# A change to a kernel

A Trainium2 kernel in raw Bass. Each change is traced through the code before it is run; then its result is given, and at the end why.

## The inputs

From the reference program:

~~~python
kernel_name = 'mk_early_fusion_d1_tok_img1024_r4_3e199c'
~~~

The reference program's inputs, by name, type and shape:

~~~text
x: float32 [32, 3, 96, 96]
txt: float32 [32, 128, 256]
L0_tok_W_lin: float32 [256, 768]
L0_tok_b_lin: float32 [256]
L0_tok_class_token: float32 [1, 1, 256]
L0_tok_position_embeddings: float32 [1, 37, 256]
L0_attn_Wq: float32 [256, 256]
L0_attn_bq: float32 [256]
L0_attn_Wk: float32 [256, 256]
L0_attn_bk: float32 [256]
L0_attn_Wv: float32 [256, 256]
L0_attn_bv: float32 [256]
L0_attn_Wp: float32 [256, 256]
L0_attn_bp: float32 [256]
L0_ffn_norm_weight: float32 [256]
L0_ffn_router_w: float32 [8, 256]
L0_ffn_router_b: float32 [8]
L0_ffn_fc1_w: float32 [8, 1024, 256]
L0_ffn_fc1_b: float32 [8, 1024]
L0_ffn_fc2_w: float32 [8, 256, 1024]
L0_ffn_fc2_b: float32 [8, 256]
~~~

## The kernel

This version passes the check below. Parts that the changes do not touch are left out, as marked.

~~~python
from contextlib import ExitStack
import numpy as np
import concourse.bass as bass
from concourse import mybir
F32 = mybir.dt.float32
F32R = mybir.dt.float32r
BF16 = mybir.dt.bfloat16
U32 = mybir.dt.uint32
I32 = mybir.dt.int32
ALU = mybir.AluOpType
ACT = mybir.ActivationFunctionType
AX = mybir.AxisListType
B, CH, IMG, PATCH = 32, 3, 96, 16
NP = (IMG // PATCH) ** 2
F = CH * PATCH * PATCH
D = 256
NTXT = 128
T = 1 + NP + NTXT
NH, HD = 16, 16
HC = 128 // HD
STEP = 4
TPAD = 168
S = TPAD // STEP * (STEP - 1)
TE = T + 1
NE, FF = 8, 1024
NTOK = B * T
CAP = NTOK // NE
EPS = 1e-5
NEG = -1e30
MROW = 96
KF = F // 128
KD = D // 128
KFF = FF // 128
GB = 3
NG = -(-B // GB)
SEG = 128 // NE
SEGT = NTOK // SEG
A = 110
NA = CAP // A
NK = SEGT // A
NCOL = NK * NE * SEG
TPE = NK * SEG
NV = 5
HALF = CAP // 2
STEPS, UNROLL = 15, 3
SV_AT, TOK_AT = 4, 6
NPAIR = B // 2
RT = 3
NT = NPAIR * RT
HROWS = 112
# ... lines 51 to 53 left out
SMALL = 65
SK = 28
XP = ((0, 1), (1, 4), (4, NG))
# ... lines 57 to 59 left out
def _columns():
# ... lines 61 to 70 left out
    f32["slot_edges"] = np.broadcast_to(np.arange(NA + 1) * float(A), (128, NA + 1))
# ... lines 72 to 74 left out
    t = np.arange(T)
# ... lines 76 to 82 left out
    mt[:S, :, :T] = m.T[:, None, :]
    mt = mt.reshape(128, 2 * TE)
    bf["mask_keys"] = mt
    bf["iota"] = np.broadcast_to(np.arange(A), (128, A))
    k, _, s = np.meshgrid(np.arange(NK), np.arange(NE), np.arange(SEG), indexing="ij")
    bf["tile_no"] = np.broadcast_to((s * NK + k).reshape(1, NCOL), (128, NCOL))
    return f32, bf
def constants():
    out = []
    for cols, table, dt in zip(_columns(), (CF, CB), (np.dtype("float32"), np.dtype("bfloat16"))):
        at = 0
        for name, a in cols.items():
            table[name] = (at, at + a.shape[1])
# ... lines 96 to 102 stand in the diff
            return ctx.enter_context(nc.sbuf_tensor(name, shape, dt))
        def sem(name):
            return ctx.enter_context(nc.semaphore(name))
        xn_rows = nc.dram_tensor("xn_rows", (NTOK, D), F32, kind="Internal").ap()
        cf = sb("cf", [128, const_f.shape[1]])
        cb = sb("cb", [128, const_b.shape[1]], BF16)
        def kf(name):
            return cf[:, CF[name][0]:CF[name][1]]
        def kb(name):
# ... lines 112 to 121 stand in the diff
        mv, mv2 = sb("mv", [128, RT, 2]), sb("mv2", [128, RT, 2])
        vv, vv2 = sb("vv", [128, RT]), sb("vv2", [128, RT])
        rs, rs2 = sb("rs", [128, RT]), sb("rs2", [128, RT])
        L = sb("L", [128, NT, NE])
        tk = sb("tk", [128, 16])
        tku = sb("tku", [128, 10], U32)
        H = sb("H", [128, NT * D])
# ... lines 129 to 142 left out
        ONEB = cut(H, TPE, A, dt=BF16)
        W1 = cut(H, 2, KD, FF)
        W2 = cut(H, 2, KFF, D)
        R_ARENA = sb("r_arena", [128, 8520])
# ... lines 147 to 150 left out
        PT = cut(R_ARENA, 4, 4, T)
# ... lines 152 to 157 left out
        yw = cut(R_ARENA, NA, D)
# ... lines 159 to 161 left out
        GT, EQ, CUM, SEL, POS = [cut(R_ARENA, SEGT) for _ in range(5)]
# ... lines 163 to 170 left out
        a_t = cut(R_ARENA, TPE)
        b_t = cut(R_ARENA, TPE, dt=BF16)
        at[0] = 4 * 4 * T + 2 * KD * PAIR + KD * T + 3 * RT * D + KD * PAIR
        VAL = cut(R_ARENA, NCOL, NV + 1, dt=BF16)
        slotv = cut(R_ARENA, 2, NV, NA)
        tokf = cut(R_ARENA, 2, NA)
        tok_w = cut(R_ARENA, 2, NA)
        tok = tok_w.bitcast(I32)
        wslot = cut(R_ARENA, 2, NA)
        with ExitStack() as early:
# ... lines 181 to 190 left out
            q_hi, q_lo = sb1("q_hi", [128, 2, KD, TE], F32R), sb1("q_lo", [128, 2, KD, TE], F32R)
            k_hi, k_lo = sb1("k_hi", [128, 2, KD, S], F32R), sb1("k_lo", [128, 2, KD, S], F32R)
            minus_s = sb1("minus_s", [2, HC, 2, S])
            mT = sb1("mT", [128, 2, TE], F32R)
            mx = sb1("mx", [128, 2, NH])
            xn1 = sb1("xn1", [128, RT, D])
# ... lines 197 to 205 stand in the diff
        hT_hi, hT_lo = sb("hT_hi", [128, KFF, CAP], F32R), sb("hT_lo", [128, KFF, CAP], F32R)
        ps_all = ctx.enter_context(nc.psum_tensor("ps_all", [128, 8, 512], F32))
        def bank(i):
            return ps_all[:, i, :]
        def v_rows(i, w, j):
            return V[:, i].rearrange("p w x -> p (w x)")[:, w * 272 - 16 * w + j * 32:w * 272 - 16 * w + j * 32 + 32]
        x_in = [sem(f"x_in{i}") for i in range(3)]
        h_in = [sem(f"h_in{i}") for i in range(4)]
        wl_in, add_in, cf_in, cb_in, w_in, vec_in, row_in = [sem(n) for n in (
            "wl_in", "add_in", "cf_in", "cb_in", "w_in", "vec_in", "row_in")]
        addend_ready = sem("addend_ready")
        cls_moved = [sem(f"cls_moved{i}") for i in range(3)]
        moved = [sem(f"moved{i}") for i in range(NPAIR)]
        emb_mm, emb_ready = sem("emb_mm"), sem("emb_ready")
        bvB_ready, bpe_done, bpe_ready = sem("bvB_ready"), sem("bpe_done"), sem("bpe_ready")
        pinit_done, minus_in, minus_set = sem("pinit_done"), sem("minus_in"), sem("minus_set")
        ln1_chain, ln1_stats, rs1_chain, rs1_ready, xn1_ready = [sem(n) for n in (
            "ln1_chain", "ln1_stats", "rs1_chain", "rs1_ready", "xn1_ready")]
        ln2_chain, ln2_stats, rs2_chain, rs2_ready, xc_ready, xn2_ready = [sem(n) for n in (
            "ln2_chain", "ln2_stats", "rs2_chain", "rs2_ready", "xc_ready", "xn2_ready")]
        bp_added, t1_done, xnT_ready, q_done, q_ready, k_done, k_ready, v_done, v_ready = [sem(n) for n in (
            "bp_added", "t1_done", "xnT_ready", "q_done", "q_ready", "k_done", "k_ready", "v_done", "v_ready")]
        q_hi_ready, k_hi_ready, rows_done, max_ready, mt_done, mT_ready = [sem(n) for n in (
            "q_hi_ready", "k_hi_ready", "rows_done", "max_ready", "mt_done", "mT_ready")]
        st_done, exp_done, pv_done, rs_sum, yT_ready, proj_done, resid_ready = [sem(n) for n in (
            "st_done", "exp_done", "pv_done", "rs_sum", "yT_ready", "proj_done", "resid_ready")]
        t2_done, xn2T_ready, logit_done, logit_ready = [sem(n) for n in (
            "t2_done", "xn2T_ready", "logit_done", "logit_ready")]
        h_stored = sem("h_stored")
        qk_packed = [sem(f"qk_packed{i}") for i in range(3)]
        m_packed = [sem(f"m_packed{i}") for i in range(3)]
        passed = {eng: sem(f"passed_{n}") for n, eng in (("pool", nc.gpsimd), ("act", nc.scalar), ("dve", nc.vector),
                                                       ("pe", nc.tensor), ("sp", nc.sync))}
        xnK_ready = sem("xnK_ready")
        xn_stored = [sem("xn_stored0"), sem("xn_stored1")]
        sm_chain, sm_shift, sm_exp, probs_ready, pt_done, R_ready = [sem(n) for n in (
            "sm_chain", "sm_shift", "sm_exp", "probs_ready", "pt_done", "R_ready")]
        tk_chain, cnt_ready, tot_done = sem("tk_chain"), sem("cnt_ready"), sem("tot_done")
        sl_chain, cnt2_ready, off_done, slots_ready, st_t_done = [sem(n) for n in (
# ... lines 245 to 257 stand in the diff
        def apart(eng):
            eng.sem_inc(passed[eng], 1)
        block = ctx.enter_context(nc.Block())
        ROUNDS = range(-4, B + 2)
        @block.sync
        def _(sp):
            cols = [slice(a * GB * NP, min(B, z * GB) * NP) for a, z in XP]
            def load_x(i):
                sp.dma_start(xT_s[:, :, cols[i]], xT[:, :, cols[i]]).then_inc(x_in[i], 16)
            def load_h(i):
                a, z = HP[i]
                sp.dma_start(H4[0:HROWS, a:z], h0[:, a * RT:z * RT, :].rearrange("p (n r) d -> p n r d", r=RT))\
                  .then_inc(h_in[i], 16)
            def place_cls(a, z, i):
                sp.dma_start(H4[0:1, a:z, 0, :], cls_s[a:z, 0, :]).then_inc(cls_moved[i], 16)
                sp.dma_start(H4[T - A:T - A + 1, a:z, 1, :], cls_s[a:z, 0, :]).then_inc(cls_moved[i], 16)
            def move_embedded(m):
                g, j = divmod(m, GB)
                n, u = divmod(m, 2)
                p = 1 + u * (T - A)
                sp.wait_ge(emb_ready, g + 1)
                sp.dma_start(H4[p:p + NP, n, u, :], emb[j * NP:(j + 1) * NP, g, :]).then_inc(moved[n], 16)
            def pack(n):
                i, h = n % 3, n % 2
                if n >= 3:
                    sp.wait_ge(st_done, 4 * n - 8)
                else:
                    sp.wait_ge(pinit_done, (3, 5, 6)[n])
                sp.wait_ge(q_ready, n + 1)
                for row, src in enumerate((q_hi, q_hi, q_lo)):
                    sp.dma_start(Qp[32 * row:32 * row + 32, i, :, :].bitcast(F32), src[:, h, :, :].bitcast(F32)).then_inc(qk_packed[i], 16)
                sp.wait_ge(k_ready, n + 1)
# ... lines 290 to 293 left out
            def pack_max(n):
                sp.wait_ge(mT_ready, n + 1)
                sp.dma_start(Qp[MROW:MROW + 2, n % 3, :, :].bitcast(F32), mT[0:NH, n % 2, :].bitcast(F32))\
                  .then_inc(m_packed[n % 3], 16)
            def store_h(p):
                sp.wait_ge(resid_ready, RT * p + RT)
                rows = out.rearrange("b t d -> (b t) d").rearrange("(n r q) d -> n q r d", r=RT, q=A)
                sp.dma_start(rows[p], H4[0:A, p]).then_inc(h_stored, 16)
            def store_xn(p):
                sp.wait_ge(xn2_ready, RT * p + RT)
                rows = xn_rows.rearrange("(n r q) d -> n q r d", r=RT, q=A)
                sp.dma_start(rows[p], xn2[0:A, p % 2]).then_inc(xn_stored[p % 2], 16)
# ... lines 306 to 308 left out
            sp.wait_ge(addend_ready, 2)
            sp.wait_ge(h_in[0], 16)
# ... lines 311 to 316 left out
            sp.wait_ge(h_in[1], 16)
# ... lines 318 to 321 left out
            for b in ROUNDS:
# ... lines 323 to 325 left out
                if b == -1:
                    move_embedded(4)
                    move_embedded(5)
                    sp.wait_ge(h_in[2], 16)
                    sp.wait_ge(h_in[3], 16)
# ... lines 331 to 337 left out
                if 0 <= b + 1 < B:
                    pack_max(b + 1)
                if u == 1 and 0 <= n - 1 < NPAIR:
                    store_xn(n - 1)
            sp.wait_ge(h_stored, 16 * NPAIR)
# ... lines 343 to 350 stand in the diff
                sp.dma_start(W1[:, u, :, :], w1[e].rearrange("(k p) f -> p k f", p=128)).then_inc(w1_in[u], 16)
                sp.wait_ge(w2_split, KFF * e - KFF)
                apart(sp)
                sp.dma_start(W2[:, u, :, :], w2[e].rearrange("(k p) d -> p k d", p=128)).then_inc(w2_in[u], 16)
            with sp.Fori(1, NE // 2) as it:
                for u in range(2):
                    weights(2 * it + u, u)
            sp.wait_ge(scattered, 16 * NA * NE)
        @block.gpsimd
        def _(pool):
# ... lines 361 to 368 left out
            def rstd1(n):
                pool.wait_ge(ln1_stats, RT * n + RT)
                apart(pool)
                pool.tensor_scalar(vv[0:A, :], mv[0:A, :, 1], EPS, 1.0, ALU.add, ALU.mult).then_inc(rs1_chain, 1)
# ... lines 373 to 375 left out
            def add_bp(n):
# ... lines 377 to 381 left out
                for r in range(RT):
                    pool.tensor_tensor(H4[0:A, n, r, :], H4[0:A, n, r, :], bpe[0:A, :], ALU.add).then_inc(bp_added, 1)
# ... lines 384 to 437 left out
            pool.tensor_copy(vals[:, 0], kf("row")[0:A, 0:1].to_broadcast([A, NCOL])).then_inc(vals_ready, 1)
# ... lines 439 to 462 left out
            def scatter(e, u, again):
                for a in range(NA):
                    pool.wait_ge(y_ready, NA * e + a + 1)
                    apart(pool)
                    if again and a == 0:
                        pool.wait_ge(scattered, 16 * NA * e)
                        apart(pool)
                    pool.indirect_dma_start(rows_out, bass.IndirectOffsetOnAxis(tok[0:A, u, a:a + 1], 0),
                                            yw[0:A, a, :], None, bounds_check=NTOK - 1,
                                            compute_op=ALU.add).then_inc(scattered, 16)
            def regather(e, u):
                pool.wait_ge(xet_done, 4 * e)
# ... lines 475 to 486 left out
        def _(act):
            act.dma_start(wl_s[:, :, :], wl).then_inc(wl_in, 16)
            act.dma_start(add_s[0:GB * NP], addrows).then_inc(add_in, 16)
            act.dma_start(cls_s[:, :, :], clsrows).then_inc(add_in, 16)
            act.dma_start(cf[:, :], const_f).then_inc(cf_in, 16)
            act.dma_start(W_s[:, :, :, :], watt).then_inc(w_in, 16)
            act.dma_start(minus_s[:, :, :, :], minus).then_inc(minus_in, 16)
            act.dma_start(vec_s[:, :], vecs).then_inc(vec_in, 16)
            act.dma_start(row_s[:, :], rowv.rearrange("(o n) -> o n", o=1).to_broadcast([128, 2 * D + NE]))\
               .then_inc(row_in, 16)
            act.dma_start(cb[:, :], const_b).then_inc(cb_in, 16)
# ... lines 498 to 504 left out
            def copy_q(n):
# ... lines 506 to 508 left out
                for c in range(KD):
                    act.activation(q_hi[:, n % 2, c, :], bank(6)[:, c * TE:(c + 1) * TE], ACT.Identity,
                                   bias=bq_s[:, c:c + 1]).then_inc(q_hi_ready, 1)
            def copy_k(n):
                act.wait_ge(k_done, n + 1)
                for c in range(KD):
                    act.activation(k_hi[:, n % 2, c, :], bank(7)[:, c * S:(c + 1) * S], ACT.Identity,
                                   bias=bk_s[:, c:c + 1]).then_inc(k_hi_ready, 1)
# ... lines 517 to 542 left out
            for b in ROUNDS:
# ... lines 544 to 555 left out
                    exps(b, 2)
                if u == 1 and n + 2 < NPAIR:
                    copy_xnT(n + 2)
                if 0 <= b < B:
                    exps(b, 3)
                if u == 1 and 0 <= n - 1 < NPAIR:
# ... lines 562 to 569 stand in the diff
            def high_W1(e, u, seen):
                act.wait_ge(w1_in[u], seen)
                for k in range(KD):
                    act.activation(W1_hi[:, k, :], W1[:, u, k, :], ACT.Copy).then_inc(w1_hi_ready, 1)
            def gelus(e):
                for f in range(KFF):
                    for j in range(2):
# ... lines 577 to 607 stand in the diff
                n = min(GB, B - g * GB) * NP
                for i, (a, z) in enumerate(XP):
                    if g == a:
                        pe.wait_ge(x_in[i], 16)
                if g >= 4:
                    pe.wait_ge(emb_ready, g - 3)
                for k in range(KF):
                    mm = pe.matmul(bank(g % 4)[0:n, 0:D], xT_s[:, k, g * GB * NP:g * GB * NP + n], wl_s[:, k, :],
                                   start=(k == 0), stop=(k == KF - 1))
                mm.then_inc(emb_mm, 1)
            def transposes1(n, c, free):
# ... lines 619 to 622 left out
                for r in range(RT):
                    mm = pe.transpose(bank(7 - c)[:, r * A:(r + 1) * A], xn1[0:A, r, c * 128:(c + 1) * 128],
                                      ident[0:A, 0:A])
                mm.then_inc(t1_done, 1)
            def queries(n, free):
# ... lines 628 to 630 left out
                for c in range(KD):
                    for k in range(KD):
                        mm = pe.matmul(bank(6)[:, c * TE:(c + 1) * TE], W_q[:, k, c * 128:(c + 1) * 128],
                                       xnT[:, h, k, u * T:u * T + TE], start=(k == 0), stop=(k == KD - 1))
                mm.then_inc(q_done, 1)
            def keys(n, free):
# ... lines 637 to 639 left out
                for c in range(KD):
                    for k in range(KD):
                        mm = pe.matmul(bank(7)[:, c * S:(c + 1) * S], W_k[:, k, c * 128:(c + 1) * 128],
                                       xnK[:, h, k, u * S:(u + 1) * S], start=(k == 0), stop=(k == KD - 1))
                mm.then_inc(k_done, 1)
            def values(n):
# ... lines 646 to 648 left out
                for k in range(KD):
                    mm = pe.matmul(bank(6)[0:S, 0:D], xnK[:, h, k, u * S:(u + 1) * S], W_v[:, k, :],
                                   start=(k == 0), stop=(k == KD - 1))
                mm.then_inc(v_done, 1)
            def row_scores(n, i, free):
# ... lines 654 to 659 left out
                if i < 4:
                    rows, cols, pairs, at_row, mask = 128, S, range(2 * i, 2 * i + 2), BIG0, kb("mask_big")
                    masked = dst[0:rows, 0:4 * S].rearrange("p (h s) -> p h s", s=S)[:, :, SK:S]
                else:
                    rows, cols, pairs, at_row, mask = SMALL, SK, range(HC), 0, kb("mask_small")[0:SMALL]
# ... lines 665 to 667 left out
                for j, h in enumerate(pairs):
                    mm = pe.matmul(dst[0:rows, 2 * j * cols:2 * (j + 1) * cols].rearrange("p (w s) -> p w s", w=2),
                                   Qp[0:MROW, q, h, at_row:at_row + rows], Kp[0:MROW, q, h, :, 0:cols],
                                   start=False, stop=(j == len(pairs) - 1), skip_group_check=True)
                mm.then_inc(rows_done, 1)
            def max_transposes(n):
                pe.wait_ge(max_ready, 5 * n + 5)
                pe.transpose(bank(5)[0:NH, 0:SMALL], mx[0:SMALL, 1, :], ident[0:SMALL, 0:SMALL])
                pe.transpose(bank(5)[0:NH, BIG0:T], mx[:, 0, :], ident).then_inc(mt_done, 1)
            def key_scores(b, g):
# ... lines 678 to 685 left out
                for k in range(2):
                    dst = bank(k)
                    pe.matmul(dst[0:S, 0:2 * TE], ident_b[0:S, 0:S], kb("mask_keys")[0:S, :], start=True, stop=False)
                    for j in range(2):
                        h = 4 * (g // 2) + 2 * k + j
                        mm = pe.matmul(dst[0:S, j * TE:(j + 1) * TE], Kp[0:MROW + 2, q, h, g % 2, :],
                                       Qp[0:MROW + 2, q, h, :], start=False, stop=(j == 1))
                mm.then_inc(st_done, 1)
            def mix_values(b, c):
# ... lines 695 to 699 left out
                for w in range(2):
                    for part in range(2):
                        for j in range(4):
                            dst = bank(2 + c)[32 * j:32 * j + 32, part * T:(part + 1) * T]
                            lhs = v_rows(b % 3, w, 4 * c + j)[0:S] if part == 0 else ones_eo[0:S, w, :]
                            mm = pe.matmul(dst, lhs, PT[0:S, 2 * c + w, j, :], start=(w == 0 and part == 0),
                                           stop=(w == 1), skip_group_check=True)
                mm.then_inc(pv_done, 1)
            def project(p, r, free):
# ... lines 709 to 711 left out
                for k in range(KD):
                    mm = pe.matmul(bank(7 - r % 2)[0:A, 0:D], yT[:, p % 2, k, r * A:(r + 1) * A], W_p[:, k, :],
                                   start=(k == 0), stop=(k == KD - 1))
                mm.then_inc(proj_done, 1)
            def transposes2(p, c, free):
# ... lines 717 to 719 left out
                for r in range(RT):
                    mm = pe.transpose(bank(7 - c)[:, r * A:(r + 1) * A], xn2[0:A, p % 2, r, c * 128:(c + 1) * 128],
                                      ident[0:A, 0:A])
                mm.then_inc(t2_done, 1)
            def route(p):
                pe.wait_ge(xn2T_ready, 2 * p + 2)
                for r in range(RT):
                    for k in range(KD):
                        mm = pe.matmul(bank(7)[0:A, r * NE:(r + 1) * NE], xn2T[:, k, r * A:(r + 1) * A], rw_s[:, k, :],
                                       start=(k == 0), stop=(k == KD - 1))
                mm.then_inc(logit_done, 1)
# ... lines 731 to 744 left out
            def bias_through():
                pe.wait_ge(bvB_ready, 1)
                for k in range(KD):
                    mm = pe.matmul(bank(5)[0:A, 0:D], bvB[:, k, :], W_p[:, k, :], start=(k == 0), stop=(k == KD - 1))
# ... lines 749 to 834 left out
            for r in range(RT):
                mm = pe.transpose(bank(0)[:, r * A:(r + 1) * A], pr_t[0:A, r * 128:(r + 1) * 128], ident[0:A, 0:A])
            mm.then_inc(pt_done, 1)
            with pe.Fori(0, STEPS) as it:
                pe.wait_ge(cnt_ready, 3 * it + 3)
# ... lines 840 to 846 left out
            for k in range(NK):
                mm = pe.transpose(bank(5)[0:A, k * 128:(k + 1) * 128], POS[:, k * A:(k + 1) * A], ident)
            mm.then_inc(st_t_done, 1)
            def first_tokens():
                pe.wait_ge(oh_ready, NK + 1)
                for i in range(TPE):
                    mm = pe.matmul(bank(6)[0:A, 0:2 * NA], ONEB[0:A, i, :],
                                   RHS[0:A, i, 0:2, :].rearrange("p v a -> p (v a)"),
                                   start=(i == 0), stop=(i == TPE - 1))
                mm.then_inc(idx_done, 1)
            def first_weights():
                pe.wait_ge(ohw_ready, 1)
                for i in range(TPE):
                    mm = pe.matmul(bank(4)[0:A, 0:(NV - 2) * NA], ONEB[0:A, i, :],
                                   RHW[0:A, i, :, :].rearrange("p v a -> p (v a)"),
                                   start=(i == 0), stop=(i == TPE - 1))
                mm.then_inc(idxw_done, 1)
            def slot_values(e, again):
                pe.wait_ge(oh_ready, (NK + 1) * (e + 1))
                if again:
                    pe.wait_ge(xeT_ready, 4 * e)
                for i in range(TPE):
                    mm = pe.matmul(bank(6)[0:A, 0:NV * NA], ONEB[0:A, i, :],
                                   RHS[0:A, i, :, :].rearrange("p v a -> p (v a)"),
                                   start=(i == 0), stop=(i == TPE - 1))
                mm.then_inc(idx_done, 1)
            def expert_transposes(e, parts=range(4)):
                if 0 in parts:
                    pe.wait_ge(gathered, 16 * NA * (e + 1))
                for i in parts:
                    c, half = i // 2, i % 2
                    if i == 1:
                        pe.wait_ge(tok_ready, e + 1)
                    if i >= 2:
                        pe.wait_ge(xeT_ready, 4 * e + i - 1)
                    for a in range(3):
                        mm = pe.transpose(bank(7 - half)[:, a * A:(a + 1) * A],
                                          xe[0:A, 3 * half + a, c * 128:(c + 1) * 128], ident[0:A, 0:A])
                    mm.then_inc(xet_done, 1)
            def fc1(e, parts):
                if 0 in parts:
                    pe.wait_ge(xeT_ready, 4 * e + 4)
                    pe.wait_ge(w1_split, KD * e + KD)
# ... lines 890 to 897 stand in the diff
                        for i, (w, x, k) in enumerate(terms):
# ... lines 899 to 938 stand in the diff
            dve.tensor_tensor(add_s[0:GB * NP, 0, :], add_s[0:GB * NP, 0, :], add_s[0:GB * NP, 1, :], ALU.add)\
               .then_inc(addend_ready, 1)
            dve.tensor_tensor(cls_s[:, 0, :], cls_s[:, 0, :], cls_s[:, 1, :], ALU.add).then_inc(addend_ready, 1)
            dve.wait_ge(addend_ready, 2)
            def embedded(g):
                n = min(GB, B - g * GB) * NP
                dve.wait_ge(emb_mm, g + 1)
                dve.tensor_tensor(emb[0:n, g, :], bank(g % 4)[0:n, 0:D], add_s[0:n, 0, :], ALU.add)\
# ... lines 947 to 954 left out
            def normalise(n, dst, m, r, ready):
                for t in range(RT):
                    dve.tensor_scalar(dst[0:A, t, :], H4[0:A, n, t, :], m[0:A, t, 0:1], r[0:A, t:t + 1],
                                      ALU.subtract, ALU.mult).then_inc(ready, 1)
# ... lines 959 to 1004 left out
            def copy_mT(n):
# ... lines 1006 to 1008 left out
                dve.tensor_copy(mT[0:NH, n % 2, 0:T], bank(5)[0:NH, 0:T]).then_inc(mT_ready, 1)
            def heads_out(b, c):
                n, u = divmod(b, 2)
                dve.wait_ge(pv_done, 2 * b + c + 1)
                dve.reciprocal(rS[:, c, :], bank(2 + c)[:, T:2 * T]).then_inc(rs_sum, 1)
# ... lines 1014 to 1018 left out
            def copy_logits(p):
                dve.wait_ge(logit_done, p + 1)
                bias = rb_s[0:A, :].rearrange("p (o e) -> p o e", o=1).to_broadcast([A, RT, NE])
# ... lines 1022 to 1024 left out
            def round_of(b):
# ... lines 1026 to 1041 left out
                if b == -1:
# ... lines 1043 to 1047 left out
                    dve.tensor_tensor(bpe[0:A, :], bank(5)[0:A, 0:D], bp_s[0:A, :], ALU.add).then_inc(bpe_ready, 1)
# ... lines 1049 to 1103 left out
            with dve.Fori(0, STEPS // UNROLL) as it:
                for i in range(UNROLL):
# ... lines 1106 to 1109 left out
                    for c, scratch in enumerate((GT, EQ, CUM)):
                        dve.tensor_scalar(scratch[:, :], R[:, :], tku[:, 4 + c:5 + c].bitcast(F32), None, ALU.is_ge,
                                          ALU.add, accum_out=tk[:, 1 + c:2 + c]).then_inc(cnt_ready, 1)
# ... lines 1113 to 1146 left out
            dve.tensor_scalar(POS[:, :], POS[:, :], -1.0, None, ALU.add).then_inc(slots_ready, 1)
# ... lines 1148 to 1151 left out
            def slots(e):
# ... lines 1153 to 1160 left out
                dve.tensor_reduce(a_t[0:A, :], GE[0:A, :, 1:NA], AX.X, ALU.add).then_inc(slot_chain, 1)
# ... lines 1162 to 1164 left out
                dve.scalar_tensor_tensor(place(b_t), place(a_t), -float(A), by_col(pos_t)[:, :, e, :],
                                         ALU.mult, ALU.add).then_inc(slot_chain, 1)
# ... lines 1167 to 1180 left out
            def one_hot_places(e, parts=range(NK)):
                iota = kb("iota")[0:A, :].rearrange("p (o a) -> p o a", o=1).to_broadcast([A, SEG, A])
                if e == 1:
                    dve.wait_ge(idxw_done, 1)
                for k in parts:
                    place = b_t[0:A, k * SEG:(k + 1) * SEG].rearrange("p (s o) -> p s o", o=1)\
                        .to_broadcast([A, SEG, A])
                    dve.tensor_tensor(ONEB[0:A, k * SEG:(k + 1) * SEG, :], place, iota, ALU.is_equal)\
                       .then_inc(oh_ready, 1)
            def gate_weights():
# ... lines 1191 to 1197 left out
                parts = VAL[0:A, :, :].rearrange("p c v -> p v c")
# ... lines 1199 to 1202 left out
            def first_token_ids():
# ... lines 1204 to 1207 left out
                dve.scalar_tensor_tensor(tokf[0:A, 0, :], slotv[0:A, 0, 1, :], float(A), slotv[0:A, 0, 0, :],
                                         ALU.mult, ALU.add).then_inc(tok_chain, 1)
                dve.wait_ge(tok_chain, 2)
                dve.tensor_copy(tok[0:A, 0, :], tokf[0:A, 0, :]).then_inc(tok_ready, 1)
            def first_slot_weights():
                dve.wait_ge(idxw_done, 1)
                dve.tensor_copy(slotv[0:A, 0, 2:NV].rearrange("p v a -> p (v a)"), bank(4)[0:A, 0:(NV - 2) * NA])\
                   .then_inc(tok_chain, 1)
                dve.wait_ge(tok_chain, 3)
                dve.tensor_tensor(wslot[0:A, 0, :], slotv[0:A, 0, 2, :], slotv[0:A, 0, 3, :], ALU.add)\
                   .then_inc(tok_chain, 1)
                dve.wait_ge(tok_chain, 4)
                dve.tensor_tensor(wslot[0:A, 0, :], wslot[0:A, 0, :], slotv[0:A, 0, 4, :], ALU.add)\
                   .then_inc(wslot0_ready, 1)
                dve.wait_ge(wslot0_ready, 1)
            def tokens(e, u, again):
                dve.wait_ge(idx_done, e + 1)
                if again:
                    dve.wait_ge(scattered, 16 * NA * (e - 1))
                dve.tensor_copy(slotv[0:A, u].rearrange("p v a -> p (v a)"), bank(6)[0:A, 0:NV * NA])\
                   .then_inc(tok_chain, 1)
                dve.wait_ge(tok_chain, 4 * e + 1)
                dve.scalar_tensor_tensor(tokf[0:A, u, :], slotv[0:A, u, 1, :], float(A), slotv[0:A, u, 0, :],
                                         ALU.mult, ALU.add).then_inc(tok_chain, 1)
                dve.tensor_tensor(wslot[0:A, u, :], slotv[0:A, u, 2, :], slotv[0:A, u, 3, :], ALU.add)\
                   .then_inc(tok_chain, 1)
                dve.wait_ge(tok_chain, 4 * e + 3)
                dve.tensor_tensor(wslot[0:A, u, :], wslot[0:A, u, :], slotv[0:A, u, 4, :], ALU.add)\
                   .then_inc(tok_chain, 1)
# ... lines 1237 to 1250 stand in the diff
                    dve.tensor_tensor(W1_lo[:, k, :], W1[:, u, k, :], W1_hi[:, k, :].bitcast(F32), ALU.subtract)\
                       .then_inc(w1_split, 1)
            def low_xeT(e, parts=range(4)):
                for i in parts:
                    at_i = (slice(None), i // 2, slice((i % 2) * HALF, (i % 2 + 1) * HALF))
                    dve.wait_ge(xe_hi_ready, 4 * e + i + 1)
                    dve.tensor_tensor(xeT_lo[at_i], bank(7 - i % 2)[:, 0:HALF], xeT_hi[at_i].bitcast(F32),
                                      ALU.subtract).then_inc(xeT_ready, 1)
            def hidden(e, u, seen, parts):
                if 0 in parts:
                    dve.wait_ge(w2_in[u], seen)
                for f in parts:
                    if e > 0:
                        dve.tensor_copy(W2_hi[:, f, :], W2[:, u, f, :]).then_inc(w2_hi_ready, 1)
                    for j in range(2):
                        n = 2 * f + j
                        cols = slice(j * HALF, (j + 1) * HALF)
                        dve.wait_ge(gelu_done, 32 * e + 2 * n + 2)
                        dve.tensor_tensor(hT_lo[:, f, cols], h_raw[:, n % 4, :], hT_hi[:, f, cols].bitcast(F32),
                                          ALU.subtract).then_inc(h_ready, 1)
                    if e == 0:
                        continue
                    dve.wait_ge(w2_hi_ready, KFF * e + f + 1)
                    dve.tensor_tensor(W2_lo[:, f, :], W2[:, u, f, :], W2_hi[:, f, :].bitcast(F32), ALU.subtract)\
                       .then_inc(w2_split, 1)
            def expert(e, u, seen, more, again):
                v = 1 - u
                if e == 0:
                    for k in range(NK):
                        hidden(0, 0, seen, range(2 * k, 2 * k + 2))
                        one_hot_places(1, range(k, k + 1))
# ... lines 1282 to 1308 stand in the diff
            value_columns(0, RHS, 0, 2, oh_ready)
            one_hot_places(0)
            first_token_ids()
            gate_weights()
            value_columns(0, RHW, 2, NV - 2, ohw_ready)
# ... lines 1314 to 1323 stand in the diff
    import concourse.bacc as _bacc
    from concourse.bass_utils import run_bass_kernel_spmd as _run
    a = {k: np.asarray(v) for k, v in inputs.items()}
    f4 = np.float32
    const_f, const_b = constants()
    perm = np.arange(D).reshape(HC // 2, KD, 2, HD).transpose(1, 2, 3, 0).reshape(D)
    minus = np.zeros((2, HC, 2, S), f4)
    for w in range(2):
        minus[w, :, w] = -1.0
    x = a["x"].reshape(B, CH, IMG // PATCH, PATCH, IMG // PATCH, PATCH)
    x = x.transpose(1, 3, 5, 0, 2, 4).reshape(KF, 128, B * NP).transpose(1, 0, 2)
    rows = lambda w: w.reshape(-1, 128, w.shape[-1]).transpose(1, 0, 2)
    cols = lambda v: v.reshape(-1, 128).T
    pos = a["L0_tok_position_embeddings"][0]
    h0 = np.zeros((B, T, D), f4)
    h0[:, 1 + NP:] = a["txt"]
    tiles = np.zeros((HROWS, NT, D), f4)
    tiles[:A] = h0.reshape(NT, A, D).transpose(1, 0, 2)
# ... lines 1342 to 1344 left out
    arrays = {
        "xT": x,
        "wl": rows(a["L0_tok_W_lin"].T),
        "h0": tiles,
        "addrows": np.stack([patch_pos, b_lin], axis=1),
        "clsrows": np.stack([cls, pos0], axis=1),
        "minus": minus,
        "watt": np.stack([rows(attn("Wq")[:, perm]), rows(attn("Wk")[:, perm]), rows(attn("Wv")), rows(attn("Wp"))],
# ... lines 1353 to 1362 stand in the diff
    nc = _bacc.Bacc("TRN2", target_bir_lowering=False, num_devices=1)
    args = [nc.dram_tensor(k, v.shape, mybir.dt.from_np(v.dtype), kind="ExternalInput").ap() for k, v in arrays.items()]
    out = nc.dram_tensor("out", (B, T, D), F32, kind="ExternalOutput").ap()
    build(nc, *args, out)
    r = _run(nc, [arrays], core_ids=[0])
    return r.results[0]["out"]
~~~

## The check

Each version is built for the chip and then run in the instruction-level simulator with its race detector on. The run must end, and the outputs must be finite and agree with the reference within bounds. A version can fail by a data race, a semaphore race, a deadlock, NaN or inf, wrong values, a read of memory that it has not written, or a refusal by the build. The simulator fills memory that was never written with NaN and refuses most reads of bytes that still belong to an earlier tile.

## Change 1, to the kernel above

~~~diff
--- before.py
+++ after.py
@@ -96,7 +96,7 @@
             at += a.shape[1]
         out.append(np.concatenate([np.asarray(a, np.float32) for a in cols.values()], axis=1).astype(dt))
     return out
-def build(nc, xT, wl, h0, addrows, clsrows, minus, watt, vecs, rowv, w1, w2, b2, const_f, const_b, out):
+def build(nc, xT, wl, h0, addrows, clsrows, minus, watt, vecs, rowv, w1, w2, const_f, const_b, out):
     ctx = ExitStack()
     with ctx:
         def sb(name, shape, dt=F32):
@@ -112,10 +112,11 @@
             return cb[:, CB[name][0]:CB[name][1]]
         ident, ident_b = kf("ident"), kb("ident_b")
         ones_eo = kf("ones_eo").rearrange("p (w n) -> p w n", w=2)
-        vec_s = sb("vec_s", [128, 3 * KD + NE * KFF + KD * NE])
+        vec_s = sb("vec_s", [128, 3 * KD + NE * KFF + KD * NE + NE * KD])
         bq_s, bk_s, bvT = [vec_s[:, i * KD:(i + 1) * KD] for i in range(3)]
         b1_s = vec_s[:, 3 * KD:3 * KD + NE * KFF].rearrange("p (e f) -> p e f", e=NE)
-        rw_s = vec_s[:, 3 * KD + NE * KFF:].rearrange("p (k n) -> p k n", k=KD)
+        rw_s = vec_s[:, 3 * KD + NE * KFF:3 * KD + NE * KFF + KD * NE].rearrange("p (k n) -> p k n", k=KD)
+        b2_s = vec_s[:, 3 * KD + NE * KFF + KD * NE:].rearrange("p (e k) -> p e k", e=NE)
         row_s = sb("row_s", [128, 2 * D + NE])
         bp_s, nw_s, rb_s = row_s[:, 0:D], row_s[:, D:2 * D], row_s[:, 2 * D:]
         st, st2 = sb("st", [128, RT, 6]), sb("st2", [128, RT, 6])
@@ -197,9 +198,9 @@
             xnT = sb1("xnT", [128, 2, KD, PADC])
             xnK = sb1("xnK", [128, 2, KD, 2 * S])
             V = sb1("V", [128, 3, 2, 272])
-        xe, b2_s = sb("xe", [128, NA, D]), sb("b2_s", [128, NE, D])
+        xe, yS = sb("xe", [128, NA, D]), sb("yS", [128, KD, CAP])
         RHW, warm = sb("RHW", [128, TPE, NV - 2, NA], BF16), sb("warm", [128, 1])
-        yt, RHS = sb("yt", [128, 2, D]), sb("RHS", [128, TPE, NV, NA], BF16)
+        RHS = sb("RHS", [128, TPE, NV, NA], BF16)
         xeT_hi, xeT_lo = sb("xeT_hi", [128, KD, CAP], F32R), sb("xeT_lo", [128, KD, CAP], F32R)
         W1_hi, W1_lo = sb("W1_hi", [128, KD, FF], F32R), sb("W1_lo", [128, KD, FF], F32R)
         W2_hi, W2_lo = sb("W2_hi", [128, KFF, D], F32R), sb("W2_lo", [128, KFF, D], F32R)
@@ -245,13 +246,13 @@
             "sl_chain", "cnt2_ready", "off_done", "slots_ready", "st_t_done")]
         oh_ready, idx_done, tok_chain, tok_ready = [sem(n) for n in ("oh_ready", "idx_done", "tok_chain", "tok_ready")]
         gathered = sem("gathered")
-        xet_done, xeT_ready, fc1_done, h_ready, fc2_done, y_chain, y_ready = [sem(n) for n in (
-            "xet_done", "xeT_ready", "fc1_done", "h_ready", "fc2_done", "y_chain", "y_ready")]
+        xet_done, xeT_ready, fc1_done, h_ready, fc2_done, y_ready = [sem(n) for n in (
+            "xet_done", "xeT_ready", "fc1_done", "h_ready", "fc2_done", "y_ready")]
         scattered = sem("scattered")
         vals_ready, warm_set, warm_in, slot_chain, ohw_ready, idxw_done, wslot0_ready = [sem(n) for n in (
             "vals_ready", "warm_set", "warm_in", "slot_chain", "ohw_ready", "idxw_done", "wslot0_ready")]
         w1_in, w2_in = [sem("w1_in0"), sem("w1_in1")], [sem("w2_in0"), sem("w2_in1")]
-        b2_in = sem("b2_in")
+        y_evac, yt_done = sem("y_evac"), sem("yt_done")
         w1_hi_ready, w1_split, w2_hi_ready, w2_split = [sem(n) for n in (
             "w1_hi_ready", "w1_split", "w2_hi_ready", "w2_split")]
         xe_hi_ready, gelu_done = sem("xe_hi_ready"), sem("gelu_done")
@@ -343,8 +344,6 @@
             for e in range(2):
                 sp.dma_start(W1[:, e, :, :], w1[e].rearrange("(k p) f -> p k f", p=128)).then_inc(w1_in[e], 16)
                 sp.dma_start(W2[:, e, :, :], w2[e].rearrange("(k p) d -> p k d", p=128)).then_inc(w2_in[e], 16)
-            for e in range(NE):
-                sp.dma_start(b2_s[0:A, e, :], b2[e:e + 1, :].to_broadcast([A, D])).then_inc(b2_in, 16)
             def weights(e, u):
                 sp.wait_ge(w1_split, KD * e - KD)
                 apart(sp)
@@ -562,8 +561,8 @@
                     copy_xn2T(n - 1)
             act.wait_ge(sm_shift, 1)
             act.activation(L[0:A, :, :], L[0:A, :, :], ACT.Exp).then_inc(sm_exp, 1)
-            def high_xeT(e):
-                for i in range(4):
+            def high_xeT(e, parts):
+                for i in parts:
                     act.wait_ge(xet_done, 4 * e + i + 1)
                     act.activation(xeT_hi[:, i // 2, (i % 2) * HALF:(i % 2 + 1) * HALF], bank(7 - i % 2)[:, 0:HALF],
                                    ACT.Copy).then_inc(xe_hi_ready, 1)
@@ -577,31 +576,38 @@
                         n = 2 * f + j
                         act.wait_ge(fc1_done, 16 * e + n + 1)
                         apart(act)
-                        if n >= 4 or not isinstance(e, int):
+                        if 16 * e + n >= 4:
                             act.wait_ge(h_ready, 16 * e + n - 3)
                             apart(act)
                         act.activation(hT_hi[:, f, j * HALF:(j + 1) * HALF], bank(n % 4)[:, 0:HALF], ACT.Gelu,
                                        bias=b1_s[:, e, f:f + 1]).then_inc(gelu_done, 1)
                         act.activation(h_raw[:, n % 4, :], bank(n % 4)[:, 0:HALF], ACT.Gelu,
                                        bias=b1_s[:, e, f:f + 1]).then_inc(gelu_done, 1)
+            def evacuate(e, quarters):
+                for q in quarters:
+                    j, c = q // 2, q % 2
+                    act.wait_ge(fc2_done, 4 * e + q + 1)
+                    if e >= 1 and c == 0:
+                        act.wait_ge(yt_done, NA * (e - 1) + 3 * j + 3)
+                    act.activation(yS[:, c, j * HALF:(j + 1) * HALF], bank(4 + c)[:, 0:HALF], ACT.Identity,
+                                   bias=b2_s[:, e, c:c + 1]).then_inc(y_evac, 1)
             high_W1(0, 0, 16)
             act.wait_ge(w2_in[0], 16)
             for f in range(KFF):
                 act.activation(W2_hi[:, f, :], W2[:, 0, f, :], ACT.Copy).then_inc(w2_hi_ready, 1)
             act.activation(warm[:, :], kf("row"), ACT.Gelu)
-            high_xeT(0)
-            gelus(0)
-            high_W1(1, 1, 16)
-            high_xeT(1)
-            with act.Fori(0, NE // 2 - 1) as it:
-                gelus(2 * it + 1)
-                high_W1(2 * it + 2, 0, 16 * it + 32)
-                high_xeT(2 * it + 2)
-                gelus(2 * it + 2)
-                high_W1(2 * it + 3, 1, 16 * it + 32)
-                high_xeT(2 * it + 3)
-            act.wait_ge(h_ready, 16 * (NE - 1))
-            gelus(NE - 1)
+            high_xeT(0, range(4))
+            for e in range(NE):
+                gelus(e)
+                if e + 1 < NE:
+                    high_W1(e + 1, (e + 1) % 2, 16 * ((e + 1) // 2) + 16)
+                evacuate(e, range(0, 2))
+                if e + 1 < NE:
+                    high_xeT(e + 1, range(0, 2))
+                evacuate(e, range(2, 3))
+                if e + 1 < NE:
+                    high_xeT(e + 1, range(2, 4))
+                evacuate(e, range(3, 4))
         @block.tensor
         def _(pe):
             def embed(g):
@@ -890,8 +896,10 @@
                 for f in parts:
                     for j in range(2):
                         n = 2 * f + j
-                        if n >= 4 or not isinstance(e, int):
+                        if 16 * e + n >= 4:
                             pe.wait_ge(h_ready, 16 * e + n - 3)
+                        if e >= 1 and n < 2:
+                            pe.wait_ge(y_ready, NA * (e - 1) + 2 + n)
                         cols = slice(j * HALF, (j + 1) * HALF)
                         terms = [(w, x, k) for k in range(KD)
                                  for w, x in ((W1_hi, xeT_hi), (W1_hi, xeT_lo), (W1_lo, xeT_hi))]
@@ -899,40 +907,56 @@
                             mm = pe.matmul(bank(n % 4)[:, 0:HALF], w[:, k, f * 128:(f + 1) * 128], x[:, k, cols],
                                            start=(i == 0), stop=(i == len(terms) - 1))
                         mm.then_inc(fc1_done, 1)
-            def fc2(e, tiles):
-                for a in tiles:
-                    if not (isinstance(e, int) and e == 0 and a < 2):
-                        pe.wait_ge(y_ready, NA * e + a - 1)
-                    rows = slice(a * A, (a + 1) * A)
-                    terms = [(h, w, f) for f in range(KFF)
-                             for h, w in ((hT_hi, W2_hi), (hT_hi, W2_lo), (hT_lo, W2_hi))]
-                    for i, (h, w, f) in enumerate(terms):
-                        if a == 0 and i % 3 == 0:
-                            pe.wait_ge(h_ready, 16 * e + 2 * f + 2)
+            def fc2(e, quarters):
+                for q in quarters:
+                    j, c = q // 2, q % 2
+                    if j == 1:
+                        pe.wait_ge(y_evac, 4 * e + c + 1)
+                    elif e >= 1:
+                        pe.wait_ge(y_ready, NA * (e - 1) + 5 + c)
+                    cols = slice(j * HALF, (j + 1) * HALF)
+                    terms = [(w, h, f) for f in range(KFF)
+                             for w, h in ((W2_hi, hT_hi), (W2_lo, hT_hi), (W2_hi, hT_lo))]
+                    for i, (w, h, f) in enumerate(terms):
+                        if q == 0 and i % 3 == 0:
+                            pe.wait_ge(h_ready, 16 * e + 2 * f + 1)
                             pe.wait_ge(w2_split, KFF * e + f + 1)
-                        mm = pe.matmul(bank(4 + a % 2)[0:A, 0:D], h[:, f, rows], w[:, f, :],
+                        if q == 2 and i == 0:
+                            pe.wait_ge(h_ready, 16 * e + 16)
+                        mm = pe.matmul(bank(4 + c)[:, 0:HALF], w[:, f, c * 128:(c + 1) * 128], h[:, f, cols],
                                        start=(i == 0), stop=(i == len(terms) - 1))
                     mm.then_inc(fc2_done, 1)
+            y_place = ((0, 0), (0, D), (1, 0), (4, 0), (4, D), (5, 0))
+            def output_rows(e, tiles):
+                for a in tiles:
+                    at_bank, at_col = y_place[a]
+                    if a % 3 == 0:
+                        pe.wait_ge(y_evac, 4 * e + 2 * (a // 3) + 2)
+                    for c in range(KD):
+                        mm = pe.transpose(bank(at_bank)[0:A, at_col + c * 128:at_col + (c + 1) * 128],
+                                          yS[:, c, a * A:(a + 1) * A], ident)
+                    mm.then_inc(yt_done, 1)
             first_tokens()
             first_weights()
             expert_transposes(0)
-            def expert(e):
-                first = isinstance(e, int) and e == 0
-                fc1(e, range(0, KFF if first else SV_AT))
-                slot_values(e + 1, True)
-                fc1(e, range(KFF if first else SV_AT, KFF))
-                fc2(e, range(0, 4))
-                expert_transposes(e + 1, range(0, 2))
-                fc2(e, range(4, 5))
-                expert_transposes(e + 1, range(2, 4))
-                fc2(e, range(5, NA))
-            expert(0)
-            with pe.Fori(0, NE // 2 - 1) as it:
-                expert(2 * it + 1)
-                expert(2 * it + 2)
-            pe.wait_ge(h_ready, 16 * (NE - 1))
-            fc1(NE - 1, range(KFF))
-            fc2(NE - 1, range(NA))
+            for e in range(NE):
+                split = KFF if e == 0 else SV_AT
+                fc1(e, range(0, 1))
+                if e >= 1:
+                    output_rows(e - 1, range(3, NA))
+                fc1(e, range(1, split))
+                if e + 1 < NE:
+                    slot_values(e + 1, True)
+                fc1(e, range(split, KFF))
+                fc2(e, range(0, 2))
+                if e + 1 < NE:
+                    expert_transposes(e + 1, range(0, 2))
+                fc2(e, range(2, 3))
+                output_rows(e, range(0, 3))
+                if e + 1 < NE:
+                    expert_transposes(e + 1, range(2, 4))
+                fc2(e, range(3, 4))
+            output_rows(NE - 1, range(3, NA))
         @block.vector
         def _(dve):
             dve.wait_ge(add_in, 32)
@@ -1237,14 +1261,12 @@
                 dve.tensor_copy(tok[0:A, u, :], tokf[0:A, u, :]).then_inc(tok_ready, 1)
             def weigh(e, u, tiles, again):
                 for a in tiles:
-                    dve.wait_ge(fc2_done, NA * e + a + 1)
+                    at_bank, at_col = ((0, 0), (0, D), (1, 0), (4, 0), (4, D), (5, 0))[a]
+                    dve.wait_ge(yt_done, NA * e + a + 1)
                     if again and a == 0:
                         dve.wait_ge(scattered, 16 * NA * e)
-                    dve.tensor_tensor(yt[0:A, a % 2, :], bank(4 + a % 2)[0:A, 0:D], b2_s[0:A, e, :], ALU.add)\
-                       .then_inc(y_chain, 1)
-                    dve.wait_ge(y_chain, NA * e + a + 1)
-                    dve.tensor_scalar(yw[0:A, a, :], yt[0:A, a % 2, :], wslot[0:A, u, a:a + 1], None, ALU.mult)\
-                       .then_inc(y_ready, 1)
+                    dve.tensor_scalar(yw[0:A, a, :], bank(at_bank)[0:A, at_col:at_col + D], wslot[0:A, u, a:a + 1],
+                                      None, ALU.mult).then_inc(y_ready, 1)
             def low_W1(e, u, parts=range(KD)):
                 for k in parts:
                     dve.wait_ge(w1_hi_ready, KD * e + k + 1)
@@ -1282,27 +1304,21 @@
                     hidden(0, 0, seen, range(2 * NK, KFF))
                     tokens(1, 1, again)
                 else:
-                    hidden(e, u, seen, range(0, TOK_AT))
+                    hidden(e, u, seen, range(0, 1))
+                    weigh(e - 1, v, range(3, NA), e > 1)
+                    hidden(e, u, seen, range(1, TOK_AT))
                     tokens(e + 1, v, again)
                     hidden(e, u, seen, range(TOK_AT, KFF))
-                low_W1(e + 1, v, range(0, 1))
-                weigh(e, u, range(0, 1), again)
-                low_W1(e + 1, v, range(1, KD))
-                weigh(e, u, range(1, 2), again)
+                low_W1(e + 1, v)
                 if more:
                     one_hot_values(e + 2)
-                weigh(e, u, range(2, 3), again)
+                low_xeT(e + 1, range(0, 2))
                 if more:
                     one_hot_places(e + 2, range(0, 1))
-                weigh(e, u, range(3, 4), again)
-                low_xeT(e + 1, range(0, 2))
-                if more:
-                    one_hot_places(e + 2, range(1, 2))
-                weigh(e, u, range(4, 5), again)
+                weigh(e, u, range(0, 3), again)
                 low_xeT(e + 1, range(2, 4))
                 if more:
-                    one_hot_places(e + 2, range(2, NK))
-                weigh(e, u, range(5, NA), again)
+                    one_hot_places(e + 2, range(1, NK))
             dve.wait_ge(h_stored, 16 * NPAIR)
             dve.wait_ge(vals_ready, 2)
             slots(0)
@@ -1314,10 +1330,11 @@
             one_hot_values(1)
             low_xeT(0)
             first_slot_weights()
-            dve.wait_ge(b2_in, 16 * NE)
             for e in range(NE - 1):
                 expert(e, e % 2, 16 * (e // 2) + 16, e + 2 < NE, e > 0)
-            hidden(NE - 1, 1, 8 * NE, range(KFF))
+            hidden(NE - 1, 1, 8 * NE, range(0, 1))
+            weigh(NE - 2, 0, range(3, NA), True)
+            hidden(NE - 1, 1, 8 * NE, range(1, KFF))
             dve.wait_ge(tok_chain, 4 * NE)
             weigh(NE - 1, 1, range(NA), True)
 def kernel(**inputs):
@@ -1353,10 +1370,11 @@
                          axis=1),
         "vecs": np.concatenate([cols(attn("bq")[perm]), cols(attn("bk")[perm]), cols(attn("bv")),
                                 cols(a["L0_ffn_fc1_b"].reshape(-1)),
-                                rows(a["L0_ffn_router_w"].T).reshape(128, -1)], axis=1),
+                                rows(a["L0_ffn_router_w"].T).reshape(128, -1), cols(a["L0_ffn_fc2_b"].reshape(-1))],
+                               axis=1),
         "rowv": np.concatenate([attn("bp"), a["L0_ffn_norm_weight"], a["L0_ffn_router_b"]]),
         "w1": a["L0_ffn_fc1_w"].transpose(0, 2, 1),
-        "w2": a["L0_ffn_fc2_w"].transpose(0, 2, 1), "b2": a["L0_ffn_fc2_b"],
+        "w2": a["L0_ffn_fc2_w"].transpose(0, 2, 1),
         "const_f": const_f, "const_b": const_b,
     }
     arrays = {k: np.ascontiguousarray(v) for k, v in arrays.items()}
~~~

### Trace

Step 1. The hunks in order.
- build loses the b2 argument.
- vec_s grows by NE*KD = 16 columns, with slices rw_s and b2_s.
- b2_s and yt are removed and yS [128, 2, 660] F32 is added.
- y_chain and b2_in are removed; y_evac and yt_done are added.
- SP drops the b2 loads.
- ACT: high_xeT takes parts, gelus has one condition, evacuate reads banks 4 and 5 into yS, and the Fori is unrolled.
- PE: fc1 gains y_ready waits, fc2 computes transposed quarters, and output_rows transposes yS into banks 0, 1, 4 and 5; unrolled.
- DVE: weigh reads those banks, and expert is reordered so tiles 3 to 5 of e-1 are weighed after the first hidden of e.
- Host: vecs gains the fc2_b columns, and "b2" leaves arrays.

Step 2. Space, bytes per partition. Old b2_s was 8*256*4 = 8192 and yt was 2048. yS is 2*660*4 = 5280 and vec_s adds 64. The total shrinks.

Step 3. Host layout. cols(fc2_b.reshape(-1)) gives [128, 16] with column e*2+k, and b2_s is "p (e k)" with e = 8. Feature c*128+p sits in b2_s[p, e, c], and fc2 quarter c produces features c*128..c*128+127 on partitions. The bias operand [128,1] is legal for ACT. Argument order in arrays and in build agrees after the removal.

Step 4. fc2 arithmetic. W2_hi[:, f, c*128:...] is stationary (128 rows, 128 columns) and hT_hi[:, f, cols] is moving with 330 columns. The output is bank(4+c)[:, 0:330], under 512. The terms are hi*hi, lo*hi, hi*lo, as before. output_rows turns yS[:, c, a*110:...] into [110, 128] with a 128x128 identity, all F32. Tiles 0..2 need columns 0..329, which are quarters 0 and 1, hence y_evac 4e+2. Tiles 3..5 wait for 4e+4. Values agree.

Step 5. Could the new order deadlock? Take e = 1. PE fc1(1, f=0), n=0 waits y_ready 2 and n=1 waits 3. DVE increments these in weigh(0, 0..2) at the end of expert(0), after yt_done 1..3, which PE issued in expert 0. PE then runs output_rows(0, 3..5) on y_evac 4, from ACT's last evacuate(0, 3). ACT evacuate(1, 0) waits yt_done 3 and evacuate(1, 2) waits yt_done 6, both earlier in PE order. expert_transposes(2, i=2) waits xeT_ready 9, from low_xeT(2, 0..1), which DVE issues before weigh(1, 0..2). Last trip, e = 7: output_rows(7, 3..5) follows fc2 q=3, and DVE weigh(7, all) follows. No cycle appears.

Step 6. Bank reuse. output_rows(e, 0..2) writes banks 0 and 1, last read by gelus n = 12 and 13; fc2 q=2 has waited h_ready 16e+16, after both gelus. fc1(e+1) n=0 waits for tiles 0 and 1 to be weighed, n=1 for tile 2. fc2(e+1) q=0 waits y_ready 6e+5 (bank 4, tiles 3 and 4), q=1 waits 6e+6 (tile 5). Reuse between rounds is covered.

Step 7. Within a round, is a bank shared by two engines at once? y_place puts tiles 0 and 1 in bank 0. PE does `mm.then_inc(yt_done, 1)` after tile 0 and goes straight to tile 1 at columns 256..511 of bank 0, with no wait, since a % 3 is 1. DVE weigh(e, 0) waits only `NA * e + a + 1`, then reads bank 0 columns 0..255. PE write and DVE read hit the same bank and the same quadrants with nothing between them. The Trainium skill's PSUM page says a different address in the same bank and quadrant still collides. Tiles 3 and 4 do the same in bank 4. This is a bank conflict.

Step 8. The weights of fc2: who guards W2_hi? Formerly expert(e) ended on weigh(e, 5), which waited fc2_done 6e+6, so all of fc2(e) was finished before hidden(e+1) overwrote W2_hi. That tail is gone. Run e = 0 into e = 1. The DVE tail of expert(0) is weigh(0, 0..2), low_xeT(1, 2..3), then one_hot_places(2, 1..). The strongest waits there are yt_done 3 and xe_hi_ready 8. The latter comes from ACT after xet_done 8, that is expert_transposes(1, 2..3). PE issues those before `fc2(e, range(3, 4))`. The printed one_hot_places waits only when e == 1, on idxw_done.

Step 9. DVE then enters hidden(1, 1, 16, range(0, 1)): `dve.wait_ge(w2_in[u], seen)` is a load into W2[:, 1], long done. Next is `dve.tensor_copy(W2_hi[:, f, :], W2[:, u, f, :])` with f = 0, before the gelu_done wait. PE's q=3 reads W2_hi[:, 0, 128:256] in its first and third terms. No wait by DVE names fc2_done 4 or anything PE issues after q=3; weigh(0, 3..), which would imply it, comes after this hidden. The write and read are unordered. If the write is early, expert 0 uses expert 1's weights in that block.

Step 10. Does the race extend further? W2_lo[:, 0] is written after gelu_done 34, which needs fc1_done 17, issued after q=3 by PE; matmuls complete in order, so W2_lo and W2_hi for f >= 1 are safe. W1_hi(e+1) follows gelus(e), so fc1(e) is finished. hT_hi of e+1 follows fc1_done of e+1 and so fc2(e). yS half 0 is rewritten after yt_done 6(e-1)+3 and half 1 after 6(e-1)+6, both closed.

Step 11. Removed waits. b2_in goes with its loads; b2_s is now in vec_s, waited on vec_in before earlier biases, though that wait line is left out. y_chain goes with yt. The yw overwrite keeps `scattered` 36e at a == 0; for tiles 3..5 of e-1 it was already met in that expert's first weigh.

Step 12. Forecast. Deadlock, space and values look sound. Two unordered pairs remain: DVE's copy into W2_hi[:, 0] against fc2 quarter 3, and weigh of tile 0 (or 3) against the transposes of tile 1 (or 4) in one bank. Both exist on every round and both are missing order, so the race detector should report a data race, in expert 0 or at the move to expert 1, before any wrong value is compared.

Verdict before the run: it fails with a data race (chance of passing: 6 in 100).

### Result

The version failed with a data race.

~~~text
PsumBankConflict: PSUM bank conflict (core 0): DVE READ(ps_all) and the earlier PE WRITE(ps_all) both use PSUM bank 0, partitions 0-31, and nothing orders them: the earlier instruction is PE instruction #3658 and engine DVE is only synchronized with PE instructions through #3656.
Prior Instruction I-8062 :  PE Matmult out=[dt.float32@ps_all_set+384:[[4096, 110], [1, 128]]] in=[dt.float32@cf_set:[[789, 128], [1, 128]], dt.float32@yS_set+770:[[1320, 128], [1, 110]]] start_tensor_calc=True stop_tensor_calc=True is_transpose=True tile_size=(128, 128) tile_position=(0, 0)  update:S[yt_done]++1
Current Instruction I-12229 : DVE TensorScalarPtr wait:S[yt_done]>=1 out=[dt.float32@r_arena_set:[[8520, 110], [1, 256]]] in=[dt.float32@ps_all_set:[[4096, 110], [1, 256]], dt.float32@r_arena_set+8490:[[8520, 110], [1, 1]]] op0=AluOpType.mult reverse0=False op1=AluOpType.bypass reverse1=False apply_transpose=False is_tensor_scalar_addr=False is_scalar_tensor_tensor=False is_tensor_tensor_scan=False negate_second_output=False  update:S[y_ready]++1
~~~

## Trying a fix

Step 7 found this: DVE I-12229, waiting for yt_done>=1, reads bank 0 columns 0 to 255 while PE #3658 writes there; #3656 is the last PE instruction DVE knows. Both bank pairs need their second tile counted. The W2_hi race of steps 8 and 9 is mended too.

~~~diff
--- before.py
+++ after.py
@@ -1263,5 +1263,5 @@
                 for a in tiles:
                     at_bank, at_col = ((0, 0), (0, D), (1, 0), (4, 0), (4, D), (5, 0))[a]
-                    dve.wait_ge(yt_done, NA * e + a + 1)
+                    dve.wait_ge(yt_done, NA * e + (2, 2, 3, 5, 5, 6)[a])
                     if again and a == 0:
                         dve.wait_ge(scattered, 16 * NA * e)
@@ -1284,4 +1284,6 @@
                 for f in parts:
                     if e > 0:
+                        if f == 0:
+                            dve.wait_ge(fc2_done, 4 * e)
                         dve.tensor_copy(W2_hi[:, f, :], W2[:, u, f, :]).then_inc(w2_hi_ready, 1)
                     for j in range(2):
~~~

Counts 2 and 5 put both transposes of banks 0 and 4 before the first read. The count 4e puts all of fc2(e-1) before W2_hi changes. PE reaches both points without DVE work that comes after the waits, so no cycle appears. No bytes or semaphores are added. What remains is the left-out Pool loop and later rounds that the stopped run did not reach. Chance of passing: 83 in 100.

The patched version passed the check.

The run confirms that the two waits together build and pass the check; it says nothing of a chip, on which the patched version was not run. Both cure their faults and take back no part of the change. The `fc2_done` wait was not tested alone, so its race is shown by the code only.

"reads bank 0 columns 0 to 255 while PE #3658 writes there" is true of the bank only: the write covers columns 384 to 511. "both transposes of banks 0 and 4" should read both tiles: each tile takes two transposes, so each of these banks takes four, and the waits cover all four. The forecast left the Pool loop open; its lines are left out, so only the run speaks for it.

## Why change 1 failed

The rule goes by bank and 32-partition quadrant, not by address, as the Trainium skill's PSUM page states; the message names bank 0, partitions 0-31, for columns that do not overlap. Before the change each fc2 tile had bank `4 + a % 2` to itself, and `y_ready` ordered its reuse.

The fault that the stop hid has a plain rule: an overwrite must come after the buffer's last read. The tail `weigh`, up to `fc2_done` 6e+6, had supplied that for `W2_hi`.

A run on a chip would go wrong if the PSUM accesses overlap in time: that page says that the hardware raises `PSUM_COLLISION` without arbitrating, and that colliding reads mostly return wrong data.

The trace in hindsight. Step 7 decided it, naming the exact pair and its twin in bank 4.

Step 11 is false: "`scattered` 36e" should be 96e, since `16 * NA * e` has NA = 6. Step 12 is false in "Both exist on every round": the `W2_hi` overwrite needs a following expert, so it follows experts 0 to 6 only, while the first DVE read of a shared bank lacks its order in all eight.

The second fault, in steps 8 and 9, was not reached by the first run. The patched version removes it with `dve.wait_ge(fc2_done, 4 * e)` before the f = 0 copy.

Step 11 leaned on a left-out line for `vec_in`. The first result confirms the bank rule; that the patched version ran to its end bears out step 5, which found no cycle.

To carry over. When a change lets two engines use the same quadrants of one PSUM bank, check that each access of the one is ordered before or after each access of the other, whatever the columns. When consumer work is moved later, check which buffer overwrites relied on its old wait.
